# A change to a kernel

A Trainium2 kernel in raw Bass. Each change is traced through the code before it is run; then its result is given, and at the end why.

## The inputs

From the reference program:

~~~python
kernel_name = 'mk_cond_seq_d2_seqx_r2_dc1fb7'
~~~

The reference program's inputs, by name, type and shape:

~~~text
x: float32 [8, 512, 512]
condB_vol: float32 [8]
itok_B_34_63: int32 [8]
fside_Bx16xSxS_0: float32 [8, 16, 512, 512]
mask_Bx1xSxS_bk0: bool [8, 1, 512, 512]
L0_cond_w1: float32 [512, 2048]
L0_cond_b1: float32 [2048]
L0_cond_w2: float32 [2048, 512]
L0_cond_b2: float32 [512]
L0_cond_pd_w: float32 [512, 4]
L0_cond_pd_b: float32 [4]
L0_cond_vqc_w: float32 [2, 4, 3]
L0_cond_pu_w: float32 [4, 512]
L0_cond_pu_b: float32 [512]
L0_cond_q_scale: float32 [1]
L0_cond_ln_g: float32 [512]
L0_cond_ln_b: float32 [512]
L1_cond_W_ada: float32 [512, 1024]
L1_cond_b_ada: float32 [1024]
L1_cond_Wq: float32 [512, 512]
L1_cond_bq: float32 [512]
L1_cond_Wk: float32 [512, 512]
L1_cond_bk: float32 [512]
L1_cond_Wv: float32 [512, 512]
L1_cond_bv: float32 [512]
L1_cond_Wo: float32 [512, 512]
L1_cond_bo: float32 [512]
L1_cond_W1: float32 [512, 2048]
L1_cond_b1: float32 [2048]
L1_cond_W2: float32 [2048, 512]
L1_cond_b2: float32 [512]
L1_cond_g2: float32 [512]
L1_cond_beta2: float32 [512]
~~~

## The kernel

This version passes the check below. Parts that the changes do not touch are left out, as marked.

~~~python
from contextlib import ExitStack
import numpy as np
import concourse.bass as bass
from concourse import mybir
F32 = mybir.dt.float32
F32R = mybir.dt.float32r
BF16 = mybir.dt.bfloat16
U8 = mybir.dt.uint8
I32 = mybir.dt.int32
ALU = mybir.AluOpType
ACT = mybir.ActivationFunctionType
AX = mybir.AxisListType
P = 128
B, S, D, F, H = 8, 512, 512, 2048, 16
HD = D // H
KT = D // P
TT = S // P
FT = F // P
WIRES, LAYERS = 4, 2
DIM = 2 ** WIRES
# ... lines 21 to 38 left out
def wait_apart(eng, passed, *waits):
    for sem, value in waits:
        eng.wait_ge(sem, value)
    eng.sem_inc(passed, 1)
class Chain:
    def __init__(self, eng, sem):
        self.eng, self.sem, self.base, self.n = eng, sem, 0, 0
    def at(self, base):
        self.base, self.n = base, 0
    def step(self, ins):
        self.n += 1
        ins.then_inc(self.sem, 1)
    def wait(self):
        self.eng.wait_ge(self.sem, self.base + self.n)
    def __call__(self, ins):
        self.step(ins)
        self.wait()
class Setup:
    LOADS = 11
    def __init__(self, nc, ctx, take, keep, t, consts, scratch, banks, w_pass, ada_row, ampt, prob):
        sb = lambda n, s, d=F32: take(f"su_{n}", s, d)
        sem = lambda n: ctx.enter_context(nc.semaphore(f"su_{n}"))
        NV = LAYERS * WIRES * DIM + 4
# ... lines 62 to 69 left out
        self.vw = sb("vw", [DIM, LAYERS * WIRES * 3])
        self.vcoef, self.vprod = sb("vcoef", [DIM, 2, LAYERS * WIRES * 3]), sb("vprod", [DIM, 2, LAYERS * WIRES * 3])
# ... lines 72 to 75 left out
        self.zs = sb("zs", [2 * DIM + WIRES, 3, 2 * DIM])[2 * DIM:, :, :]
        self.s_in, self.ident_in, self.wada_in, self.bada_in, self.chain, self.reduced, self.sines, self.sigmoid, \
            self.silu, self.gates_set, self.circuit_mm, self.circuit_set, self.ada_mm, self.ada_rows, self.stored = map(sem, (
                "in", "ident_in", "wada_in", "bada_in", "chain", "reduced", "sines", "sigmoid",
                "silu", "gates_set", "circuit_mm", "circuit_set", "ada_mm", "ada_rows", "stored"))
    def load_ident(self, sp):
        sp.dma_start(self.keep.ident[:, :], self.consts["ident"]).then_inc(self.ident_in, 16)
    def load(self, sp):
        t, c = self.t, self.consts
        loads = [
            (self.freq[:, :], c["freqs"]), (self.voff[:, :], c["voff"]), (self.vcoef[:, :, :], c["vcoef"]),
            *((self.zs[:, i, :], c["zsign"]) for i in range(3)),
            (self.steps_i[:, :], t["itok_B_34_63"].partition_broadcast(P)),
            (self.vol[:, :], t["condB_vol"].partition_broadcast(P)),
            (self.qs[:, :], t["L0_cond_q_scale"].partition_broadcast(P)),
            (self.vw[:, :], t["L0_cond_vqc_w"].rearrange("l w a -> (l w a)").partition_broadcast(DIM)),
# ... lines 92 to 96 left out
        sp.dma_start(self.ada.rearrange("p a n -> p (a n)"), t["L1_cond_b_ada"].partition_broadcast(B)).then_inc(self.bada_in, 16)
    def load_wada(self, sp, half):
        if half == 1:
            sp.wait_ge(self.ada_mm, 1)
        src = self.t["L1_cond_W_ada"].rearrange("(k p) n -> p k n", p=P)[:, :, half * D:(half + 1) * D]
# ... lines 102 to 106 left out
    def reduce_angle(self, link, ang, off, turns):
        nc = self.nc
        link(nc.vector.tensor_tensor(turns, ang, off, ALU.add))
        link(nc.vector.tensor_scalar(turns, turns, INV_2PI, None, ALU.mult))
        link(nc.vector.tensor_scalar(turns, turns, ROUND, None, ALU.add))
        link(nc.vector.tensor_scalar(turns, turns, ROUND, None, ALU.subtract))
        for c in (C1, C2, C3):
            link(nc.vector.scalar_tensor_tensor(ang, turns, -c, ang, ALU.mult, ALU.add))
        link(nc.vector.tensor_tensor(ang, ang, off, ALU.add))
        return nc.vector.tensor_scalar(ang, ang, PI_BELOW, -PI_BELOW, ALU.min, ALU.max)
    def choices(self, dve, link):
# ... lines 118 to 120 left out
        link(nc.vector.tensor_scalar(keep.take_f[:, :], keep.take_q[:, :], -1.0, 1.0, ALU.mult, ALU.add))
        link(nc.vector.scalar_tensor_tensor(self.qs[:, :], self.qs[:, :], -1.0, self.qs[:, :], ALU.mult, ALU.max))
        link(nc.vector.tensor_scalar(keep.q_factor[:, :], keep.take_q[:, :], self.qs[:, 0:1], None, ALU.mult))
    def embedding_angles(self, dve, link):
        nc = self.nc
        link(nc.vector.tensor_copy(self.steps[:, :], self.steps_i[:, :]))
        link(nc.vector.tensor_scalar(self.steps[:, :], self.steps[:, :], 4000.0 / 100.0, None, ALU.mult))
        for k in range(KT):
            link.step(nc.vector.tensor_scalar(self.ang[:, k, :], self.steps[:, :], self.freq[:, k % 2:k % 2 + 1], None, ALU.mult))
        link.step(nc.vector.memset(self.off[:, 0:2, :], 0.0))
        link(nc.vector.memset(self.off[:, 2:4, :], PI / 2))
        self.reduce_angle(link, self.ang[:, :, :], self.off[:, :, :], self.turns[:, :, :]).then_inc(self.reduced, 1)
    def circuit_phases(self, dve, link):
        nc, vang = self.nc, self.vang
        n = LAYERS * WIRES * DIM
        theta = self.vw[:, :].rearrange("p (g a) -> p g a", a=3)[:, :, 1:2].to_broadcast([DIM, LAYERS * WIRES, DIM])
        link.step(nc.vector.tensor_scalar(vang[:, 0:n].rearrange("p (g b) -> p g b", b=DIM), theta, 0.5, None, ALU.mult))
        for c in range(2):
            link(nc.vector.tensor_tensor(self.vprod[:, c, :], self.vcoef[:, c, :], self.vw[:, :], ALU.mult))
        for c in range(2):
            for d in range(2):
                link(nc.vector.tensor_reduce(vang[:, n + 2 * c + d:n + 2 * c + d + 1], self.vprod[:, c, :], AX.X, ALU.add))
        self.reduce_angle(link, vang[:, :], self.voff[:, :], self.vturn[:, :]).then_inc(self.reduced, 1)
    def gate_products(self, dve, link):
        nc = self.nc
        n = LAYERS * WIRES * DIM
        dve.wait_ge(self.sines, 2)
        g = self.vsin[:, 0:n].rearrange("p (l u v b) -> p l u v b", l=LAYERS, u=2, v=2)
        for l in range(LAYERS):
            link(nc.vector.tensor_tensor(self.pair[:, l, :, :], g[:, l, :, 0, :], g[:, l, :, 1, :], ALU.mult))
        link(nc.vector.tensor_tensor(self.gates[:, :, :], self.pair[:, :, 0, :], self.pair[:, :, 1, :], ALU.mult))
        for c in range(2):
            nc.vector.tensor_scalar(self.rot2[:, c, :], self.gates[:, 1, :], self.vsin[:, n + 1 - c:n + 2 - c], None, ALU.mult)\
                .then_inc(self.gates_set, 1)
    def embedding_silu(self, dve):
        dve.wait_ge(self.sigmoid, 1)
        self.nc.vector.tensor_tensor(self.sig[:, :, :], self.sig[:, :, :], self.sine[:, :, :], ALU.mult).then_inc(self.silu, 1)
    def circuit_out(self, dve, link):
        nc, keep, part = self.nc, self.keep, self.part
        n = LAYERS * WIRES * DIM
# ... lines 161 to 163 left out
        link.step(nc.vector.tensor_scalar(part[:, 0, :], im, sin_b, None, ALU.mult))
        link(nc.vector.tensor_scalar(part[:, 1, :], im, cos_b, None, ALU.mult))
        for i in range(3):
            for column, phase, op in ((0, cos_b, ALU.subtract), (1, sin_b, ALU.add)):
                nc.vector.scalar_tensor_tensor(keep.circuit[:, i, column * DIM:(column + 1) * DIM], re, phase, part[:, column, :],
                                               ALU.mult, op).then_inc(self.circuit_set, 1)
# ... lines 170 to 173 left out
    def ada_out(self, dve, link, half):
        nc, ada = self.nc, self.ada
        dve.wait_ge(self.bada_in, 16)
        dve.wait_ge(self.ada_mm, half + 1)
        bank = self.banks[1 - half][0:B, :]
        if half == 0:
            link(nc.vector.tensor_tensor(ada[:, 0, :], bank, ada[:, 0, :], ALU.add))
            nc.vector.tensor_scalar(ada[:, 0, :], ada[:, 0, :], 1.0, None, ALU.add).then_inc(self.ada_rows, 1)
        else:
            nc.vector.tensor_tensor(ada[:, 1, :], bank, ada[:, 1, :], ALU.add).then_inc(self.ada_rows, 1)
# ... lines 184 to 191 left out
    def circuit_products(self, pe, p_out):
        nc = self.nc
        pe.wait_ge(self.gates_set, 2)
        pe.wait_ge(p_out, 1)
# ... lines 196 to 199 left out
    def ada_product(self, pe, half):
# ... lines 201 to 205 left out
        mm.then_inc(self.ada_mm, 1)
# ... lines 207 to 213 left out
KB = 1024
class Memory:
    def __init__(self, nc):
        self.nc = nc
    def at(self, start, name, shape, dtype=F32):
        with ExitStack() as ctx:
            if start:
                ctx.enter_context(self.nc.sbuf_tensor(f"before_{name}", [P, start], U8))
            return ctx.enter_context(self.nc.sbuf_tensor(name, shape, dtype))
    def run(self, start, end):
        here = [start]
        def take(name, shape, dtype=F32):
# ... lines 226 to 232 left out
XTH, XTL, XRES = 128 * KB, 136 * KB, 144 * KB
XIN, W_PASS, ROWS = 152 * KB, 160 * KB, 168 * KB
HIDDEN, STACK = 176 * KB, 188 * KB
ROW, PUB_ROW, PD, PT = 192 * KB, 196 * KB, 198 * KB, 200 * KB
SETUP, SMALL, COLUMNS = 202 * KB, 204 * KB, 204 * KB + 832
def ffn_stage(nc, ctx, mem, banks, small, keep, t, table, scratch, l0, out):
    L = "L0" if l0 else "L1"
# ... lines 240 to 243 left out
    at = lambda start, n, s, d=F32: mem.at(start, f"{L}_{n}", s, d)
    sem = lambda n: ctx.enter_context(nc.semaphore(f"{L}_{n}"))
    w1h, w1l = at(W1H, "w1h", [P, FT // TT, KT, TT * P], F32R), at(W1L, "w1l", [P, FT // TT, KT, TT * P], F32R)
    w2h, w2l = at(W2H, "w2h", [P, FT, D], F32R), at(W2L, "w2l", [P, FT, D], F32R)
    xin, xres, w_pass = at(XIN, "xin", [P, TT, D]), at(XRES, "xres", [P, TT, D]), at(W_PASS, "w_pass", [P, TT, D])
    xth, xtl = keep.xth, keep.xtl
    hid = [at(HIDDEN + i * 2 * KB, f"hid{i}", [P, S]) for i in range(2)]
    hh = [at(HIDDEN + (4 + i * 2) * KB, f"hh{i}", [P, S], F32R) for i in range(2)]
    hl = [at(HIDDEN + (8 + i * 2) * KB, f"hl{i}", [P, S], F32R) for i in range(2)]
    row, b2r = at(ROW, "row", [P, D]), at(ROW + 2 * KB, "b2r", [P, D])
    gain, offset = at(ROWS, "gain", [P, D]), at(ROWS + 2 * KB, "offset", [P, D])
    b1c = small("L0_b1c", [P, FT]) if l0 else at(COLUMNS, "b1c", [P, FT])
    stat, mv, power, rstd, shift = keep.stat, keep.mv, keep.power, keep.rstd, keep.shift
    turn, acc, misc = banks[0:2], banks[2:6], banks[6:8]
    consts_in, w_hi, w_lo = map(sem, ("consts_in", "w_hi", "w_lo"))
    x_in, xres_in, stored = map(sem, ("x_in", "xres_in", "stored"))
    turned, xt_hi, xt_lo = map(sem, ("turned", "xt_hi", "xt_lo"))
    h_mm, h_act, h_hi, h_lo, y_mm, y_out = map(sem, ("h_mm", "h_act", "h_hi", "h_lo", "y_mm", "y_out"))
    row_added, n_var, n_rstd, n_shift, normed = map(sem, ("row_added", "n_var", "n_rstd", "n_shift", "normed"))
    gained, affine_done, dve_chain = map(sem, ("gained", "affine_done", "dve_chain"))
    passed_dve, passed_pe = sem("passed_dve"), sem("passed_pe")
    if l0:
        pub_row = at(PUB_ROW, "pub_row", [P, D])
# ... lines 267 to 273 stand in the diff
        pdw, pdb = at(COLUMNS, "pdw", [P, KT, WIRES]), small("L0_pdb", [P, WIRES])
        angle, cos_sin = keep.angle, keep.cos_sin
        take = mem.run(SETUP, SMALL)
        pairs = take("L0_pairs", [P, 2, TT, 4])
        amp = keep.amp
        setup = Setup(nc, ctx, take, keep, t, table, scratch, misc, w_pass, ada_row, prob[0:WIRES, :], ampt)
        pd_set, p_mm, pt_out, p_turned, p_out, p_sig, halved, cs_out, amp_out, amp_turned, ampt_out, state_mm, \
            prob_hi, prob_out, up_mm, up_added, row_set, ada_in = map(sem, (
                "pd_set", "p_mm", "pt_out", "p_turned", "p_out", "p_sig", "halved", "cs_out", "amp_out", "amp_turned",
                "ampt_out", "state_mm", "prob_hi", "prob_out", "up_mm", "up_added", "row_set", "ada_in"))
    else:
        consts2_in = sem("consts2_in")
        gain0, offset0 = at(XTL, "gain0", [P, D]), at(XTL + 2 * KB, "offset0", [P, D])
        xin0 = at(W2H + 24 * KB, "xin0", [P, TT, D])
    across = lambda n: t[n].partition_broadcast(P)
    g, o = across("L0_cond_ln_g" if l0 else "L1_cond_g2"), across("L0_cond_ln_b" if l0 else "L1_cond_beta2")
    columns = (b1c[:, :], b1.rearrange("(m p) -> p m", p=P))
    wide = [(b2r[:, :], b2.partition_broadcast(P)), (gain[:, :], g), (offset[:, :], o)]
    if l0:
        urgent = [columns, (pdw[:, :, :], t["L0_cond_pd_w"].rearrange("(k p) n -> p k n", p=P))]
        consts = wide + [(pub_row[:, :], across("L0_cond_pu_b")), (pdb[:, :], across("L0_cond_pd_b"))]
# ... lines 295 to 307 left out
    w_in = [] if l0 else [sem(f"w_in{c}") for c in range(CH)]
# ... lines 309 to 311 left out
    if not l0:
        passed = [at((W2H, HIDDEN + 8 * KB, W2H + 8 * KB)[c], f"passing{c}", [P, TT, D]) for c in range(EARLY)]
        passing = passed + [(xres, w_pass)[c % 2] for c in range(EARLY, CH)]
    x_count = lambda b: (b - AHEAD) * KT
    if l0:
# ... lines 317 to 319 left out
        ring = [at((W_PASS, XRES)[i // TT] + i % TT * 2 * KB, f"ring{i}", [P, KT, P]) for i in range(2 * TT)]
        ring_in = [sem(f"ring_in{i}") for i in range(2 * TT)]
        x0_in = [sem(f"x0_in{k}") for k in range(KT)]
        urgent_in = sem("urgent_in")
# ... lines 324 to 334 left out
    def on_sync(sp):
# ... lines 336 to 343 left out
        def load_x(b):
            sp.dma_start(xin[:, :, :], rows(x_src[b])).then_inc(x_in, 16)
        def batch(b, first, last, ahead=None):
            if not last and (l0 or not first):
                sp.wait_ge(turned, x_count(b) + KT)
                load_x(b + 1)
            if l0 and last:
                ahead()
            if not first:
                store(b - 1)
                sp.wait_ge(stored, b * 16)
            else:
                sp.wait_ge(w_lo, len(pieces) if l0 else CH)
# ... lines 357 to 362 stand in the diff
                             scratch["ada"][b].partition_broadcast(P)).then_inc(ada_in, 16)
        def start(ahead):
            def body(b, first, last):
                batch(b, first, last, ahead)
            def load_piece(n):
                sp.dma_start(piece(n)[3], piece(n)[0]).then_inc(ring_in[n % len(ring)], 16)
            setup.load_ident(sp)
            for k in range(KT):
                cut = slice(k * P, (k + 1) * P)
                sp.dma_start(xin[:, :, cut], rows(x_src[0])[:, :, cut]).then_inc(x0_in[k], 16)
                if k == 1:
                    load_piece(0)
# ... lines 375 to 380 left out
            setup.load(sp)
# ... lines 382 to 388 left out
            setup.load_wada(sp, 0)
            each_batch(sp, body)
        def early(part):
            if part == 0:
                sp.dma_start(xin0[:, :, :], rows(x_src[0])).then_inc(x_in, 16)
# ... lines 394 to 418 left out
    def on_gpsimd(pool):
# ... lines 420 to 422 left out
        def norm_tile(buf, n, i, g, o):
            pool.wait_ge(normed, n * TT + i + 1)
            nc.gpsimd.tensor_tensor(buf[:, i, :], buf[:, i, :], g, ALU.mult).then_inc(gained, 1)
            pool.wait_ge(gained, n * TT + i + 1)
            nc.gpsimd.tensor_tensor(buf[:, i, :], buf[:, i, :], o, ALU.add).then_inc(affine_done, 1)
# ... lines 428 to 435 left out
        def body(b, first, last):
            if l0 and not first:
                tail(b - 1)
            if not l0 and not last:
                norm(xin, b + 1, gain[:, :], offset[:, :])
            pool.wait_ge(xres_in, b * 16 + 16)
            if l0:
                pool.wait_ge(row_set, b + 1)
            for i in range(TT):
                nc.gpsimd.tensor_tensor(xres[:, i, :], xres[:, i, :], (row if l0 else b2r)[:, :], ALU.add)\
                    .then_inc(row_added, 1)
# ... lines 447 to 468 left out
    def on_scalar(act):
# ... lines 470 to 485 left out
        def norm(buf, n):
            for i in range(TT):
                norm_tile(buf, n, i)
        def turn_out_of(b, k):
            act.wait_ge(turned, x_count(b) + k + 1)
            nc.scalar.activation(xth[:, k, :], turn[k % 2][:, :], ACT.Copy).then_inc(xt_hi, 1)
        def turn_out(b):
            for k in range(KT):
                turn_out_of(b, k)
        def run(beside=None):
            def body(b, first, last):
# ... lines 497 to 504 stand in the diff
                        act.wait_ge(h_lo, b * FT + m - 1)
                    if l0 and first and m == 0:
                        act.wait_ge(urgent_in, 16 * len(urgent))
                    nc.scalar.activation(hid[m % 2][:, :], turn[m % 2][:, :], func, bias=b1c[:, m:m + 1]).then_inc(h_act, 1)
                    if l0 and first and m == 1:
                        inputs()
                    if l0 and first and m < 7:
                        for n in range(4 * m + 4, 4 * m + 8):
                            round_piece(n)
                    if not l0 and first and m in SPLITS:
                        split_weights(SPLITS[m])
                    if l0 and first and m == 4:
                        setup.take_sines(act)
                    if l0 and first and m == 5:
                        setup.take_sigmoid(act)
# ... lines 520 to 523 left out
                    if l0 and m == 5:
                        act.wait_ge(p_out, b + 1)
                        nc.scalar.activation(angle[:, :, :], angle[:, :, :], ACT.Sigmoid).then_inc(p_sig, 1)
# ... lines 527 to 536 left out
                    if not l0 and not last and m == 8:
                        norm(xin, b + 1)
# ... lines 539 to 552 left out
    def on_vector(dve):
        link = Chain(dve, dve_chain)
        setup_link = Chain(dve, setup.chain) if l0 else None
        def split(c, k):
            _, hi, lo = chunks[c]
            dve.wait_ge(w_hi, KT * c + k + 1)
            ins = nc.vector.tensor_tensor(lo[:, k, :], passing[c][:, k, :], hi[:, k, :].bitcast(F32), ALU.subtract)
# ... lines 560 to 568 left out
        def norm_stats(buf, n):
            for i in range(TT):
                link.step(nc.vector.bn_stats(stat[:, i, :], buf[:, i, :]))
            wait_apart(dve, passed_dve, (dve_chain, link.base + link.n))
            for i in range(TT):
                link.step(nc.vector.bn_aggr(mv[:, i, :], stat[:, i, :]))
            link.wait()
            nc.vector.tensor_scalar(mv[:, :, 1], mv[:, :, 1], EPS, None, ALU.add).then_inc(n_var, 1)
        def norm_shift(n):
            dve.wait_ge(n_rstd, n + 1)
            nc.vector.scalar_tensor_tensor(shift[:, :], mv[:, :, 0], -1.0, rstd[:, :], ALU.mult, ALU.mult)\
# ... lines 580 to 585 left out
            for k in range(KT):
                turn_out_of(b, k)
        def circuit_row(b, first):
            if not first:
                dve.wait_ge(row_added, b * TT)
            link(nc.vector.tensor_scalar(row[:, :], b2r[:, :], keep.take_f[:, bass.ds(b, 1)], None, ALU.mult))
            nc.vector.scalar_tensor_tensor(row[:, :], pub_row[:, :], keep.q_factor[:, bass.ds(b, 1)], row[:, :],
                                           ALU.mult, ALU.add).then_inc(row_set, 1)
        def circuit_inputs(b):
            dve.wait_ge(p_turned, b + 1)
            halves = misc[1][:, 0:TT * 2 * WIRES].rearrange("p (t a w) -> p t w a", t=TT, a=2)
            link(nc.vector.tensor_reduce(angle[:, :, :], halves, AX.X, ALU.add))
# ... lines 598 to 603 stand in the diff
            nc.vector.tensor_scalar(cos_sin[:, 0, :, :], cos_sin[:, 1, :, :], -1.0, PI / 2, ALU.mult, ALU.add)\
                .then_inc(halved, 1)
        def circuit_amplitudes(b):
            dve.wait_ge(cs_out, b + 1)
            for h in range(2):
                for i in range(2):
                    one = cos_sin[:, i, :, 2 * h:2 * h + 1].to_broadcast([P, TT, 2])
                    two = cos_sin[:, :, :, 2 * h + 1].rearrange("p c t -> p t c")
                    link(nc.vector.tensor_tensor(pairs[:, h, :, 2 * i:2 * i + 2], one, two, ALU.mult))
            for i in range(4):
                ins = nc.vector.tensor_tensor(amp[:, :, 4 * i:4 * i + 4],
                                              pairs[:, 0, :, i:i + 1].to_broadcast([P, TT, 4]),
                                              pairs[:, 1, :, :], ALU.mult)
# ... lines 617 to 621 left out
        def circuit_add(b, i):
            dve.wait_ge(up_mm, b * TT + i + 1)
            dve.wait_ge(row_added, b * TT + i + 1)
            nc.vector.scalar_tensor_tensor(xres[:, i, :], misc[i % 2][:, :], keep.q_factor[:, bass.ds(b, 1)],
                                           xres[:, i, :], ALU.mult, ALU.add).then_inc(up_added, 1)
        def setup_step(m):
            if m == 1:
                setup.choices(dve, setup_link)
                setup.embedding_angles(dve, setup_link)
            if m == 2:
                setup.circuit_phases(dve, setup_link)
            if m == 5:
                setup.gate_products(dve, setup_link)
            if m == 6:
                setup.embedding_silu(dve)
                dve.wait_ge(consts_in, 16 * len(consts))
                circuit_row(0, True)
            if m == 7:
                setup.circuit_out(dve, setup_link)
            if m == 9:
                setup.ada_out(dve, setup_link, 0)
            if m == 11:
                setup.ada_out(dve, setup_link, 1)
        def run(beside=None):
            if l0:
                for k in range(KT):
                    turn_out_of(0, k)
                    if k == 1:
                        rest_of_piece(0)
                rest_of_piece(1)
                dve.wait_ge(urgent_in, 16 * len(urgent))
                link(nc.vector.memset(pd_zero[:, :, :], 0.0))
                link(nc.vector.tensor_copy(pd[:, :, :], pd_zero[:, :, :]))
                link(nc.vector.tensor_copy(pd[:, :, 0:WIRES], pdw[:, :, :]))
                nc.vector.tensor_tensor(pd[:, :, WIRES:2 * WIRES], pdw[:, :, :], pd[:, :, 0:WIRES].bitcast(F32),
                                        ALU.subtract).then_inc(pd_set, 1)
                rest_of_piece(2)
                rest_of_piece(3)
# ... lines 660 to 667 stand in the diff
                if l0 and not first:
                    circuit_row(b, first)
                for m in range(FT):
                    dve.wait_ge(h_act, b * FT + m + 1)
                    if not (first and m < 2):
                        dve.wait_ge(y_mm, b * FT + m - 1)
                    nc.vector.tensor_copy(hh[m % 2][:, :], hid[m % 2][:, :]).then_inc(h_hi, 1)
                    dve.wait_ge(h_hi, b * FT + m + 1)
                    nc.vector.tensor_tensor(hl[m % 2][:, :], hid[m % 2][:, :], hh[m % 2][:, :].bitcast(F32), ALU.subtract)\
                        .then_inc(h_lo, 1)
                    if l0 and first and m < 7:
                        for n in range(4 * m + 4, 4 * m + 8):
# ... lines 680 to 682 left out
                    if l0 and first:
                        setup_step(m)
                    if l0 and not first:
                        if m == 0:
                            dve.wait_ge(y_out, b * TT)
                            norm_stats(xres, 2 * b - 2)
                        if m == 2:
                            norm_shift(2 * b - 2)
                        if m == 5:
                            dve.wait_ge(affine_done, b * 2 * TT - TT)
                            norm_stats(xres, 2 * b - 1)
# ... lines 694 to 701 stand in the diff
                            circuit_amplitudes(b)
                        if m == 11:
                            circuit_halves(b)
                        if m >= 12:
                            circuit_add(b, m - 12)
                    if not l0 and not last:
                        if m == 5:
                            dve.wait_ge(x_in, b * 16 + 32)
                            norm_stats(xin, b + 1)
                        if m == 7:
                            norm_shift(b + 1)
# ... lines 713 to 717 left out
                for i in range(TT):
                    if l0:
                        dve.wait_ge(up_added, b * TT + i + 1)
                        nc.vector.scalar_tensor_tensor(xres[:, i, :], acc[i][:, :], keep.take_f[:, bass.ds(b, 1)],
                                                       xres[:, i, :], ALU.mult, ALU.add).then_inc(y_out, 1)
                    else:
                        dve.wait_ge(row_added, b * TT + i + 1)
                        nc.vector.tensor_tensor(xres[:, i, :], acc[i][:, :], xres[:, i, :], ALU.add).then_inc(y_out, 1)
                assert link.n == links, (link.n, links)
# ... lines 727 to 733 left out
        def first_stats():
            dve.wait_ge(x_in, 16)
# ... lines 736 to 738 left out
    def on_tensor(pe):
        def turn_in(b, k, ahead, buf=xin, x_ready=None):
            if k == 0 and (ahead or not l0):
                if x_ready:
                    x_ready()
                elif l0:
                    pe.wait_ge(x_in, b * 16)
                else:
                    pe.wait_ge(affine_done, b * TT + TT)
            if ahead and k < 2:
# ... lines 749 to 751 left out
            if l0 and not ahead:
# ... lines 753 to 762 left out
            split_product(pe, turn[m % 2][:, :], [(w1h[:, c, k, cut], w1l[:, c, k, cut], xth[:, k, :], xtl[:, k, :])
                                                  for k in range(KT)]).then_inc(h_mm, 1)
        def down(b, m, first):
            if first and (l0 or m % TT == 0):
                pe.wait_ge(w_lo, ready(1, m))
            pe.wait_ge(h_lo, b * FT + m + 1)
            if m == 0 and not first:
                pe.wait_ge(y_out, b * TT)
            for i in range(TT):
                cut = slice(i * P, (i + 1) * P)
                pe.matmul(acc[i][:, :], hh[m % 2][:, cut], w2h[:, m, :], start=m == 0, stop=False)
                pe.matmul(acc[i][:, :], hl[m % 2][:, cut], w2h[:, m, :], start=False, stop=False)
# ... lines 775 to 789 stand in the diff
                mm.then_inc(amp_turned, 1)
            if m == 11:
                wait_apart(pe, passed_pe, (ampt_out, b + 1))
                pe.matmul(misc[1][0:6 * DIM, :], keep.circuit[:, :, :].rearrange("p i j -> p (i j)"), ampt,
                          start=True, stop=True)\
                    .then_inc(state_mm, 1)
            if m >= 12:
                i = m - 12
                if i == 0:
                    pe.wait_ge(prob_out, b + 1)
                if i == 0 and first:
                    pe.wait_ge(setup.ada_rows, 2)
                if i >= 2:
                    pe.wait_ge(up_added, b * TT + i - 1)
                pe.matmul(misc[i % 2][:, :], stack[:, i * P:(i + 1) * P], keep.zpu[:, :], start=True, stop=True)\
                    .then_inc(up_mm, 1)
        def setup_step(m):
            if m == 6:
                setup.circuit_products(pe, p_out)
            if m == 8:
                pe.wait_ge(setup.circuit_set, 7)
                setup.ada_product(pe, 0)
            if m == 10:
                pe.wait_ge(setup.ada_rows, 1)
            if m == 11:
                setup.ada_product(pe, 1)
        def run(beside=None, x_after=None, x_ready=None):
            def inputs():
                for k in range(KT):
                    pe.matmul(misc[0][:, :], pd[:, k, :], xth[:, k, :], start=k == 0, stop=False)
                    mm = pe.matmul(misc[0][:, :], pd[:, k, :], xtl[:, k, :], start=False, stop=k == KT - 1)
                mm.then_inc(p_mm, 1)
# ... lines 822 to 830 stand in the diff
                    pe.wait_ge(xt_lo, x_count(b) + KT)
                for m in range(FT):
                    up(b, m, first)
                    if l0 and first and m == 1:
                        pe.wait_ge(pd_set, 1)
                        inputs()
                    if not l0 and first:
                        beside(m)
                    if m >= 2:
                        down(b, m - 2, first)
                    if l0:
                        circuit(b, m, first)
# ... lines 843 to 845 left out
                    for k in (2 * half, 2 * half + 1):
                        if not last:
                            turn_in(b + 1, k, True)
                        elif l0:
                            turn_in(b + 1, k, True, x_after, x_ready)
                    down(b, FT - 2 + half, first)
            if l0:
                pe.wait_ge(setup.ident_in, 16)
                for k in range(KT):
                    turn_in(0, k, False)
            each_batch(pe, body)
        return {"run": run}
# ... lines 858 to 864 stand in the diff
    with eng.Fori(0, (B - 2) // 2) as i:
        body(i * 2 + 1, 1, False, False)
        body(i * 2 + 2, 0, False, False)
    body(B - 1, (B - 1) % 2, False, True)
def attention_stage(nc, ctx, mem, banks, small, keep, t, scratch, ffn0, ffn1):
    GROUP, BLOCKS, PHASES = 4, H // 4 * TT, H // 4
    UNITS, PHASE, SLOTS = GROUP * BLOCKS, GROUP * TT, 16
    QH, QL, KH, KL = range(4)
    KEYS = {0: (1, 1), 4: (2, 0), 5: (2, 1), 6: (3, 0), 7: (3, 1), 10: (4, 0), 11: (4, 1), 15: (5, 0)}
    OUTS = {1: (0,), 2: (1,), 3: (2, 3)}
    VALUES = {9: 0, 12: 1, 13: 2, 14: 3}
    TURNS, LAST_TURNS = {5: 0, 6: 1, 8: 3}, {9: 0, 10: 1, 11: 2, 12: 3}
# ... lines 877 to 880 left out
    at = lambda start, n, s, d=F32: mem.at(start, f"at_{n}", s, d)
    sem = lambda n: ctx.enter_context(nc.semaphore(f"at_{n}"))
    weight = {n: (at(W1H + i * 8 * KB, f"w{n}h", [P, KT, D], F32R), at(W1L + i * 8 * KB, f"w{n}l", [P, KT, D], F32R))
              for i, n in enumerate("kqvo")}
    xin0, xin8, xres = at(W2H, "xin0", [P, TT, D]), at(W2H + 24 * KB, "xin8", [P, TT, D]), at(XRES, "xres", [P, TT, D])
    xin = [at((W_PASS, XIN)[i] + 4 * KB, f"xin{i + 1}", [P, 2, D]) for i in range(2)]
    nat = [at(W2H + (8 + 8 * i) * KB, f"nat{i}", [P, 4, S], F32R) for i in range(2)]
    v = [at(W2H + 24 * KB, "v0", [P, KT, D]), at(ROWS, "v1", [P, KT, D])]
    bias = at(W2L, "bias", [P, SLOTS, S])
    xth = [keep.xth, at(W2H, "xth1", [P, KT, S], F32R)]
    xtl = [keep.xtl, at(HIDDEN + 8 * KB, "xtl1", [P, KT, S], F32R)]
    cth, ctl = at(W_PASS, "cth", [P, KT, S], F32R), at(XIN, "ctl", [P, KT, S], F32R)
    mask8, mask = at(PUB_ROW, "mask8", [P, TT, S], U8), at(ROW, "mask", [P, TT, S], BF16)
    pt = at(HIDDEN, "pt", [P, GROUP, KT, P])
    over_by, normal = at(PT, "over_by", [P, S]), at(SETUP, "normal", [P, S])
# ... lines 896 to 899 left out
    bor = at(PD, "bor", [P, D])
    turn, score, gen, ctx_ps = banks[0:2], banks[2:6], banks[6], banks[7]
    s0, s1 = ffn0["sems"], ffn1["sems"]
    consts_in, w_hi, w_lo, bq_set = map(sem, ("consts_in", "w_hi", "w_lo", "bq_set"))
    w_in = [sem(f"w_in{i}") for i in range(4)]
    x_in, xres_in, stored, mask_in, mask_set = map(sem, ("x_in", "xres_in", "stored", "mask_in", "mask_set"))
    bias_in = [[sem(f"bias_in{r}{i}") for i in range(2)] for r in range(4)]
    masked, score_mm, scored, exped, turned, pt_even, pt_odd, pv_mm = map(sem, (
        "masked", "score_mm", "scored", "exped", "turned", "pt_even", "pt_odd", "pv_mm"))
    x_mm, nat_mm, v_mm, o_mm, over_mm = map(sem, ("x_mm", "nat_mm", "v_mm", "o_mm", "over_mm"))
    xt_hi, xt_lo, nat_hi, nat_lo, v_out, o_out, over_out = map(sem, (
        "xt_hi", "xt_lo", "nat_hi", "nat_lo", "v_out", "o_out", "over_out"))
    inv_set, spread_set, normed, ct_hi, ct_lo, res_ready = map(sem, (
        "inv_set", "spread_set", "normed", "ct_hi", "ct_lo", "res_ready"))
    passed_dve, passed_sp = sem("passed_dve"), sem("passed_sp")
    columns = lambda n: t[f"L1_cond_{n}"].rearrange("(m p) -> p m", p=P)
    consts = [(bqc[:, :], columns("bq")), (bkc[:, :], columns("bk")), (bvc[:, :], columns("bv")),
              (bor[:, :], t["L1_cond_bo"].partition_broadcast(P))]
    passing = [at((XIN, W_PASS, XIN, W_PASS)[c], f"passing{c}", [P, KT, D]) for c in range(4)]
# ... lines 919 to 921 left out
    def following(b, m, last):
        if m + 1 < BLOCKS:
            return b, m + 1
        return None if last else (b + 1, 0)
    def sync(sp, f0, f1):
        def load_weights(c):
            sp.dma_start(passing[c][:, :, :], chunks[c][0]).then_inc(w_in[c], 16)
        def load_bias(b, m, i):
            tile, u = divmod(m, TT)
            h = GROUP * tile + 2 * i
            src = t["fside_Bx16xSxS_0"][b, h:h + 2, u * P:(u + 1) * P, :].rearrange("h p n -> p h n")
            sp.dma_start(bias[:, m % 4 * 4 + 2 * i:m % 4 * 4 + 2 * i + 2, :], src).then_inc(bias_in[m % 4][i], 16)
# ... lines 934 to 942 stand in the diff
            sp.dma_start(mask8[:, :, :], rows(t["mask_Bx1xSxS_bk0"][0, 0])).then_inc(mask_in, 16)
            sp.wait_ge(s0["y_mm"], (B - 1) * FT + TT)
            sp.dma_start(xin0[:, :, :], rows(scratch["x1"][0])).then_inc(x_in, 16)
            for i in range(2):
                load_bias(0, 0, i)
            sp.wait_ge(w_lo, 1)
            load_weights(2)
        f0["start"](ahead)
        for m in range(1, 4):
            sp.wait_ge(s0["y_mm"], (B - 1) * FT + TT * (m + 1))
            for i in range(2):
# ... lines 954 to 957 left out
        def body(b, odd, first, last):
            for m in range(BLOCKS):
# ... lines 960 to 967 left out
                if m == 4 and not last:
# ... lines 969 to 972 left out
                    for i in range(2):
                        sp.dma_start(xin[i][:, :, :], rows(scratch["x1"][b + 1])[:, 2 * i:2 * i + 2, :]).then_inc(x_in, 16)
# ... lines 975 to 979 left out
                if m == 9:
                    if first:
                        sp.wait_ge(s0["stored"], 16 * B)
# ... lines 983 to 1005 left out
    def gpsimd(pool, f0, f1):
        def add_mask(b, m):
            if m < TT:
                pool.wait_ge(mask_set, b * TT + m + 1)
            for j in range(GROUP):
# ... lines 1011 to 1013 left out
                nc.gpsimd.tensor_tensor(tile, tile, mask[:, m % TT, :], ALU.add).then_inc(masked, 1)
        def body(b, odd, first, last):
            for m in range(BLOCKS):
# ... lines 1017 to 1026 left out
                if m == 13:
                    pool.wait_ge(xres_in, b * 16 + 16)
                    for i in range(TT):
                        nc.gpsimd.tensor_tensor(xres[:, i, :], xres[:, i, :], bor[:, :], ALU.add).then_inc(res_ready, 1)
# ... lines 1031 to 1040 left out
    def scalar(act, f0, f1):
# ... lines 1042 to 1053 left out
        def values(b, odd, i, bank, rows_done=False):
            act.wait_ge(v_mm, b * TT + i + 1)
            if rows_done:
                act.wait_ge(s0["affine_done"], B * 2 * TT)
# ... lines 1058 to 1064 left out
        def turn_out(b, m, j, first):
# ... lines 1066 to 1068 left out
            nc.scalar.activation(pt[:, j, :, :].rearrange("p k q -> p (k q)"), turn[0][:, :], ACT.Copy).then_inc(pt_even, 1)
# ... lines 1070 to 1095 left out
        def body(b, odd, first, last):
            for m in range(BLOCKS):
# ... lines 1098 to 1115 left out
                after = following(b, m, last)
# ... lines 1117 to 1149 left out
    def vector(dve, f0, f1):
        def split(c, k):
            _, hi, lo = chunks[c]
            dve.wait_ge(w_hi, KT * c + k + 1)
            if c == 1:
                ins = nc.vector.scalar_tensor_tensor(lo[:, k, :], passing[c][:, k, :], Q_SCALE, hi[:, k, :].bitcast(F32),
                                                     ALU.mult, ALU.subtract)
            else:
                ins = nc.vector.tensor_tensor(lo[:, k, :], passing[c][:, k, :], hi[:, k, :].bitcast(F32), ALU.subtract)
            if k == KT - 1:
                ins.then_inc(w_lo, 1)
        def set_mask(b, u, first):
            if u == 0:
                dve.wait_ge(mask_in, b * 16 + 16)
            if first:
                dve.wait_ge(s0["row_added"], B * TT)
            else:
                dve.wait_ge(masked, b * UNITS - UNITS + GROUP * (BLOCKS - TT + u + 1))
            nc.vector.tensor_scalar(mask[:, u, :], mask8[:, u, :], MASKED, None, ALU.mult).then_inc(mask_set, 1)
# ... lines 1169 to 1171 left out
        def nat_lo_of(b, tile, query, bank):
            dve.wait_ge(nat_hi, nat_count(b, tile, query))
            hi, lo = (QH, QL) if query else (KH, KL)
            nc.vector.scalar_tensor_tensor(nat[tile % 2][:, lo, :], bank[:, :], (bqc if query else bkc)[:, tile:tile + 1],
                                           nat[tile % 2][:, hi, :].bitcast(F32), ALU.add, ALU.subtract).then_inc(nat_lo, 1)
        def output(b, i, bank):
            dve.wait_ge(o_mm, b * TT + i + 1)
            dve.wait_ge(res_ready, b * TT + i + 1)
            nc.vector.tensor_tensor(xres[:, i, :], bank[:, :], xres[:, i, :], ALU.add).then_inc(o_out, 1)
        def scores(b, m, j):
            n = GROUP * m + j
            slot = n % SLOTS
            wait_apart(dve, passed_dve, (masked, b * UNITS + n + 1), (score_mm, b * UNITS + n + 1))
            nc.vector.tensor_tensor_reduce(bias[:, slot, :], score[j][:, :], bias[:, slot, :], -1.0, -MASKED,
                                           ALU.add, ALU.min, neg_top[:, slot:slot + 1]).then_inc(scored, 1)
        def turn_out(b, m, j, first):
# ... lines 1188 to 1190 left out
            nc.vector.tensor_copy(pt[:, j, :, :].rearrange("p k q -> p (k q)"), turn[1][:, :]).then_inc(pt_odd, 1)
        def inverse(b, phase, alone=False):
# ... lines 1193 to 1197 left out
            nc.vector.tensor_copy(spread, inv[:, :].unsqueeze(2).to_broadcast([P, PHASE, HD])).then_inc(spread_set, 1)
        def normalize(b, phase):
            dve.wait_ge(pv_mm, b * BLOCKS + TT * phase + TT)
            dve.wait_ge(over_out, b * PHASES + phase + 1)
            nc.vector.tensor_tensor(normal[:, :], ctx_ps[:, :], over_by[:, :], ALU.mult).then_inc(normed, 1)
        def context_lo(b, phase):
            dve.wait_ge(ct_hi, b * PHASES + phase + 1)
            nc.vector.scalar_tensor_tensor(ctl[:, phase, :], normal[:, :], bvc[:, phase:phase + 1],
                                           cth[:, phase, :].bitcast(F32), ALU.add, ALU.subtract).then_inc(ct_lo, 1)
        def beside(m):
# ... lines 1208 to 1210 left out
            if m == 8:
                dve.wait_ge(consts_in, 16 * len(consts))
                nc.vector.tensor_scalar(bqc[:, :], bqc[:, :], Q_SCALE, None, ALU.mult).then_inc(bq_set, 1)
# ... lines 1214 to 1223 left out
        def body(b, odd, first, last):
            for m in range(BLOCKS):
                phase, u = divmod(m, TT)
                after = following(b, m, last)
# ... lines 1228 to 1289 left out
    def tensor(pe, f0, f1):
# ... lines 1291 to 1297 left out
        def turn_x(b, k, bank, last=False):
            if k == 0 and last:
                pe.wait_ge(s1["affine_done"], TT)
            elif k == 0:
                pe.wait_ge(x_in, b * 32 + 16)
            for i in range(TT):
                tile = xin8[:, i, :] if last else xin[i // 2][:, i % 2, :]
# ... lines 1305 to 1333 left out
        def scores(b, m, first=False):
# ... lines 1335 to 1346 left out
        def context(b, odd, m, first):
# ... lines 1348 to 1354 left out
            for k in range(KT):
                for j in range(GROUP):
                    h = GROUP * tile + j
                    mm = pe.matmul(ctx_ps[j * HD:(j + 1) * HD, u * P:(u + 1) * P], v[odd][:, k, h * HD:(h + 1) * HD],
                                   pt[:, j, k, :], start=k == 0, stop=k == KT - 1)
# ... lines 1360 to 1418 left out
        f0["run"](x_after=xin0, x_ready=lambda: pe.wait_ge(x_in, 16))
        pe.wait_ge(s0["xt_lo"], B * KT + KT)
        pe.wait_ge(s0["up_added"], B * TT)
# ... lines 1422 to 1431 left out
        pe.wait_ge(s0["y_out"], B * TT)
# ... lines 1433 to 1435 left out
        def body(b, odd, first, last):
            for m in range(BLOCKS):
                after = following(b, m, last)
# ... lines 1439 to 1467 left out
class Keep:
    def __init__(self, nc, ctx):
# ... lines 1470 to 1472 left out
        self.zpu = ctx.enter_context(nc.sbuf_tensor("zpu", [6 * DIM, D], F32R))
# ... lines 1474 to 1477 left out
    def place(self, mem, small):
        self.xth, self.xtl = mem.at(XTH, "xth", [P, KT, S], F32R), mem.at(XTL, "xtl", [P, KT, S], F32R)
# ... lines 1480 to 1482 left out
        self.angle, self.cos_sin = small("angle", [P, TT, WIRES]), small("cos_sin", [P, 2, TT, WIRES])
        self.inv = self.angle[:, :, :].rearrange("p t w -> p (t w)")
        self.neg_top = self.cos_sin[:, 0, :, :].rearrange("p t w -> p (t w)")
        self.amp = self.sums[:, :].rearrange("p (t n) -> p t n", n=DIM)
def build(nc, t, consts, out):
    scratch = {"x1": nc.dram_tensor("x1_scratch", (B, S, D), F32, kind="Internal").ap(),
               "x2": nc.dram_tensor("x2_scratch", (B, S, D), F32, kind="Internal").ap(),
               "ada": nc.dram_tensor("ada_scratch", (B, 2 * D), F32, kind="Internal").ap()}
# ... lines 1491 to 1496 left out
        first = ffn_stage(nc, ctx, mem, banks, small, keep, t, consts, scratch, True, scratch["x1"])
        last = ffn_stage(nc, ctx, mem, banks, small, keep, t, consts, scratch, False, out)
# ... lines 1499 to 1515 left out
def circuit_constants():
    bit = lambda i, w: i >> (WIRES - 1 - w) & 1
    def permuted(l):
        to = []
        for i in range(DIM):
            v = [bit(i, w) for w in range(WIRES)]
            for c in range(WIRES):
                if v[c]:
                    v[(c + l + 1) % WIRES] ^= 1
            to.append(sum(x << (WIRES - 1 - w) for w, x in enumerate(v)))
# ... lines 1526 to 1529 left out
    voff = np.zeros((DIM, LAYERS * WIRES * DIM + 4), np.float64)
    vcoef = np.zeros((DIM, 2, LAYERS * WIRES * 3), np.float64)
    for k in range(DIM):
        for w in range(WIRES):
            for i in range(DIM):
                voff[k, w * DIM + i] = entry[bit(from1[k], w), bit(i, w)]
                voff[k, (WIRES + w) * DIM + i] = entry[bit(i, w), bit(k, w)]
            vcoef[k, 0, w * 3 + 2] = 0.5 if bit(from1[k], w) else -0.5
            vcoef[k, 0, (WIRES + w) * 3] = 0.5 if bit(k, w) else -0.5
            vcoef[k, 1, w * 3] = 0.5 if bit(k, w) else -0.5
        n = LAYERS * WIRES * DIM
        ones = bin(k).count("1")
        voff[k, n:] = [0.0, np.pi / 2, -np.pi / 2 * ones, np.pi / 2 - np.pi / 2 * ones]
    sign = np.array([[1.0 - 2.0 * bit(to2[j], w) for j in range(DIM)] for w in range(WIRES)])
    return voff, vcoef, np.concatenate([sign, sign], axis=1)
def constants():
    voff, vcoef, zsign = circuit_constants()
    half = D // 2
# ... lines 1548 to 1554 left out
def kernel(**inputs):
# ... lines 1556 to 1559 left out
    for name in _INS:
        a = np.ascontiguousarray(inputs[name])
# ... lines 1562 to 1566 left out
    out = nc.dram_tensor("out", (B, S, D), F32, kind="ExternalOutput").ap()
# ... lines 1568 to 1570 left out
~~~

## The check

Each version is built for the chip and then run in the instruction-level simulator with its race detector on. The run must end, and the outputs must be finite and agree with the reference within bounds. A version can fail by a data race, a semaphore race, a deadlock, NaN or inf, wrong values, a read of memory that it has not written, or a refusal by the build. The simulator fills memory that was never written with NaN and refuses most reads of bytes that still belong to an earlier tile. The race detector takes semaphore waits and drains, with what follows from them, as order. Queue order serves between TensorE's matmuls and transposes, except in the row-tile case below; on another engine it does not order a compute instruction's write after an earlier compute instruction's read, whatever the distance. It also counts as data races, when nothing orders them, two engines on one PSUM bank and 32-partition quadrant, reads included; two matmuls from different row tiles of one tiling mode into one bank and quadrant; and two Pool instructions in which different Q7 cores both read or both write the same 16 partitions, the cores being counted from each operand's start partition. A wait on an engine's compute instruction covers its earlier compute instructions. Most reads of SBUF or PSUM bytes last written under another tensor's name are refused, padding included.

## Change 1, to the kernel above

~~~diff
--- before.py
+++ after.py
@@ -267,7 +267,9 @@
         ada_row = at(ROWS + 4 * KB, "ada_row", [P, 2, D])
         pd = at(PD, "pd", [P, KT, P], F32R)
         pd_zero = row[:, :].rearrange("p (k n) -> p k n", k=KT)
-        pt = at(PT, "pt", [2 * WIRES, S])
+        pt, unused = at(PT, "pt", [2 * WIRES, S]), at(PT, "unused", [P, S])
+        pd_across = at(W_PASS, "pd_across", [P, D, WIRES])
+        pd_in = sem("pd_in")
         amp_prob = at(STACK, "amp_prob", [4 * DIM, S])
         ampt, prob = amp_prob[0:DIM, :], amp_prob[2 * DIM:4 * DIM, :]
         stack = at(STACK + 2 * KB, "stack", [6 * DIM, S], F32R)
@@ -357,6 +359,9 @@
             sp.dma_start(xres[:, :, :], rows(x_src[b])).then_inc(xres_in, 16)
             if l0 and first:
                 setup.load_wada(sp, 1)
+                sp.wait_ge(setup.ada_mm, 2)
+                across_all = t["L0_cond_pd_w"].rearrange("d w -> (d w)").partition_broadcast(P)
+                sp.dma_start(pd_across[:, :, :].rearrange("p d w -> p (d w)"), across_all).then_inc(pd_in, 16)
                 setup.store_rows(sp)
             if l0:
                 sp.dma_start(ada_row[:, :, :].rearrange("p a n -> p (a n)"),
@@ -497,8 +502,6 @@
                 def inputs():
                     act.wait_ge(p_mm, b + 1)
                     nc.scalar.activation(pt[:, :], misc[0][0:2 * WIRES, :], ACT.Copy).then_inc(pt_out, 1)
-                if l0 and not first:
-                    inputs()
                 for m in range(FT):
                     act.wait_ge(h_mm, b * FT + m + 1)
                     if not (first and m < 2):
@@ -598,6 +601,19 @@
             link(nc.vector.tensor_tensor(angle[:, :, :], angle[:, :, :],
                                          pdb[:, :].unsqueeze(1).to_broadcast([P, TT, WIRES]), ALU.add))
             nc.vector.tensor_scalar(angle[:, :, :], angle[:, :, :], 10.0, -10.0, ALU.min, ALU.max).then_inc(p_out, 1)
+        def next_inputs(b, i):
+            if i == 0:
+                wait_apart(dve, passed_dve, (x_in, b * 16), (pd_in, 16))
+            for w in range(WIRES):
+                if i or w:
+                    wait_apart(dve, passed_dve, (dve_chain, link.base + link.n))
+                link.step(nc.vector.tensor_tensor_reduce(unused[:, :], xin[:, i, :], pd_across[:, :, w], 1.0, 0.0, ALU.mult, ALU.add,
+                                                         angle[:, i, w:w + 1]))
+            if i == TT - 1:
+                link.wait()
+                link(nc.vector.tensor_tensor(angle[:, :, :], angle[:, :, :],
+                                             pdb[:, :].unsqueeze(1).to_broadcast([P, TT, WIRES]), ALU.add))
+                nc.vector.tensor_scalar(angle[:, :, :], angle[:, :, :], 10.0, -10.0, ALU.min, ALU.max).then_inc(p_out, 1)
         def circuit_angles(b):
             dve.wait_ge(p_sig, b + 1)
             link(nc.vector.tensor_scalar(cos_sin[:, 1, :, :], angle[:, :, :], PI, 0.5, ALU.mult, ALU.mult))
@@ -660,8 +676,10 @@
             ahead = link.n
             def body(b, first, last):
                 if l0:
-                    links = 1 + 2 + 1 + 4 + (0 if first else 4 * TT)
-                    link.at(ahead if first else ahead + 8 + (b - 1) * (8 + 4 * TT))
+                    following = 0 if last else TT * WIRES + 1
+                    links = 1 + (2 if first else 0) + 1 + 4 + (0 if first else 4 * TT) + following
+                    rest = TT * WIRES + 1
+                    link.at(ahead if first else ahead + 8 + rest + (b - 1) * (6 + 4 * TT + rest))
                 else:
                     links = 0 if last else 2 * TT
                     link.at(ahead + b * 2 * TT)
@@ -694,8 +712,11 @@
                         if m == 6:
                             norm_shift(2 * b - 1)
                     if l0:
-                        if m == 3:
+                        if m == 3 and first:
                             circuit_inputs(b)
+                        start = 12 if first else 8
+                        if start <= m < start + TT and not last:
+                            next_inputs(b + 1, m - start)
                         if m == 5:
                             circuit_angles(b)
                         if m == 7:
@@ -775,15 +796,15 @@
                 mm = pe.matmul(acc[i][:, :], hh[m % 2][:, cut], w2l[:, m, :], start=False, stop=m == FT - 1)
             mm.then_inc(y_mm, 1)
         def circuit(b, m, first):
-            if m == 2:
-                if not first:
-                    pe.wait_ge(up_added, b * TT)
-                wait_apart(pe, passed_pe, (pt_out, b + 1))
+            if m == 2 and first:
+                pe.wait_ge(pt_out, 1)
                 for i in range(TT):
                     mm = pe.transpose(misc[1][:, i * 2 * WIRES:(i + 1) * 2 * WIRES], pt[:, i * P:(i + 1) * P],
                                       keep.ident[0:2 * WIRES, 0:2 * WIRES])
                 mm.then_inc(p_turned, 1)
             if m == 9:
+                if not first:
+                    pe.wait_ge(up_added, b * TT)
                 pe.wait_ge(amp_out, b * 4 + 4)
                 for i in range(TT):
                     mm = pe.transpose(misc[0][0:DIM, i * P:(i + 1) * P], amp[:, i, :], keep.ident[:, :])
@@ -822,9 +843,6 @@
             def body(b, first, last):
                 if l0:
                     pe.wait_ge(xt_lo, b * KT + KT)
-                    if not first:
-                        pe.wait_ge(up_added, b * TT)
-                        inputs()
                 elif first:
                     x_ready()
                 else:
@@ -858,7 +876,7 @@
     sems = {n: s for n, s in (("turned", turned), ("xt_lo", xt_lo), ("y_mm", y_mm), ("y_out", y_out), ("h_act", h_act),
                               ("stored", stored), ("affine_done", affine_done), ("w_lo", w_lo), ("x_in", x_in))}
     if l0:
-        sems.update(row_set=row_set, row_added=row_added, p_mm=p_mm, up_added=up_added, ada_mm=setup.ada_mm)
+        sems.update(row_set=row_set, row_added=row_added, p_out=p_out, up_added=up_added)
     return {"sync": on_sync, "gpsimd": on_gpsimd, "scalar": on_scalar, "vector": on_vector, "tensor": on_tensor, "sems": sems}
 def each_pair(eng, body):
     body(0, 0, True, False)
@@ -934,9 +952,8 @@
         def ahead():
             sp.wait_ge(s0["turned"], B * KT)
             load_weights(0)
-            sp.wait_ge(s0["ada_mm"], 2)
+            sp.wait_ge(s0["p_out"], B)
             load_weights(1)
-            sp.wait_ge(s0["p_mm"], B)
             for dst, src in consts:
                 sp.dma_start(dst, src).then_inc(consts_in, 16)
             sp.wait_ge(s0["row_set"], B)
~~~

### Trace

1. The diff, hunk by hunk.
- Buffers: `unused` [P,S] at PT (2 KB, shares bytes with `pt`), `pd_across` [P,512,4] at W_PASS (8192 bytes, 160 to 168 KB, the span of `w_pass`), semaphore `pd_in`.
- Sync, first batch: wait `ada_mm` >= 2, then the DMA into `pd_across`.
- ACT: per-batch `inputs()` removed for later batches (`p_mm`, `pt_out`, `misc[0]`).
- DVE: new `next_inputs` (`xin`, `pd_across`, `unused`, `angle`, `dve_chain`, `p_out`).
- DVE: chain bases and `links` recounted.
- DVE: `circuit_inputs` only for the first batch; `next_inputs(b + 1, ·)` at m 12..15 in batch 0, m 8..11 later.
- PE: transposes of `pt` only in batch 0; the `up_added` wait moves to m == 9.
- PE: per-batch `inputs()` and its `up_added` wait removed.
- Exports and attention `ahead`: `p_out` replaces `p_mm` and `ada_mm`.

2. Are the operands legal? `tensor_tensor_reduce(out, in0, in1, 1.0, 0.0, mult, add, accum)` has the argument order of the attention call. `xin[:, i, :]` is [128,512], `pd_across[:, :, w]` is [128,512] with step 4 elements, `unused` is [128,512], the accumulator output is [128,1], all fp32 in SBUF from partition 0. No two inputs start in different quadrants. W_PASS plus 8 KB ends at ROWS, and PT plus 2 KB ends at SETUP. Legal.

3. Values. The old path multiplied `xin` transposed by `pd_w` split in two parts, and took tokens `i*P + p` back into `angle[:, i, :]`. The new path sums x[token, d] * w[d, wire] in fp32 into `angle[p, i, w]`. The broadcast of "(d w)" into "p (d w)" gives exactly `pd_across[p, d, w]`. Bias and clamp are the same lines. Values agree.

4. Is `pd_across` free of `w_pass` users when written? Sync issues `load_wada(sp, 1)`, then `sp.wait_ge(setup.ada_mm, 2)`. `ada_mm` is raised by the last matmul of each `ada_product`, so both halves are consumed. That wait also covers the second load's arrival through the product's own input wait. The readers wait `pd_in` 16, the full count. Overwriting: `load_weights(1)` in `ahead` writes W_PASS after `p_out` >= B. `p_out` gets 1 from `circuit_inputs(0)` and 7 from `next_inputs(1..7)`, total 8 = B. The eighth is raised by the clamp at body 6, m = 11, after all 16 reductions. Closed.

5. Does the new sync wait close a cycle? Sync stops in body 0 until PE m = 11 runs `ada_product(pe, 1)`, whose weights were already issued. DVE needs `pd_in` first at m = 12, and at m = 11 it already waits `ada_mm` 2 in `ada_out`. PE m = 11 needs DVE only through m = 11 at most. No cycle. For later batches DVE at m = 8 of body b waits `x_in` (b+1)*16; that load is the first thing sync does in body b, behind `turned` of batch b, which ends in body b-1. What sync finishes in body b-1 (store b-2, loads of `xres` and `ada_row`) rests on the Pool norm fed by DVE at m 5..6 of that same body. It can get there. At the end, `ahead` waits `p_out` 8, produced in body 6. No deadlock.

6. `xin` values and reuse. `next_inputs(1)` waits 16, `next_inputs(4)` 64, `next_inputs(7)` 112; the loads of batches 1..7 give exactly these. Can `load_x(b+2)` overwrite `xin` while DVE reads it? It waits `turned` = (b+1)*4+4. In bodies 1..6 the reductions end at m = 11, and `turned` for k = 3 follows `down(b, 14)` on PE, which waits `h_lo` of m = 14, later on DVE. In body 0 the tiles i = 2, 3 are read at m 14 and 15, after `h_lo` of m = 14, so that argument fails there.

7. Correcting the cover for body 0: PE's k = 2 transpose reuses `turn[0]`, which DVE must have read for k = 0 of batch 1 in `turn_out`. The wait for it is in a left-out line (749 to 762), as is the call of `turn_out` (713 to 717). DVE's `turn_out_of` needs PE's ahead transposes, which come after `up(b, 15)`. The printed structure puts that call after the m loop, so `xt_lo` would follow all reductions. A bank reuse without that wait would already be a PSUM race in the base. The deciding lines are not printed; nothing printed opposes the order. `load_weights(0)` to XIN waits `turned` 32, which falls under step 6 for body 6.

8. `unused` against `pt`. ACT writes `pt`, PE waits `pt_out` and transposes, `p_turned` rises, and DVE waits `p_turned` in `circuit_inputs(0)` at m = 3. The first write of `unused` is at m = 12. `pt` is not read again, so no read meets another name's bytes. Consecutive writes of `unused`: each reduction except i = w = 0 has `wait_apart(dve, passed_dve, (dve_chain, link.base + link.n))`, and the last one of a batch is waited by `link.wait()`. Write after write is ordered.

9. `angle`. DVE reads it in `circuit_angles(b)` at m = 5 with `link(...)`, which waits for completion. ACT's in-place Sigmoid is covered by `p_sig` b+1. The overwrite comes at m = 8 or 12. The bias add follows `link.wait()`, the clamp follows a linked add, and ACT of the next batch waits `p_out` b+2. A clean handoff. `pdb` was waited at m = 6 of batch 0 through `consts_in`.

10. Chain counts. Batch 0: 1 row + 2 inputs + 1 angles + 4 pairs + 17 = 25; base for b = 1 is ahead + 8 + 17. Middle: 1 + 1 + 4 + 16 + 17 = 39; stride 6 + 16 + 17 = 39. Last: 22, with `following` = 0, and the assert agrees. Batch 4's base is ahead + 25 + 117. The tail after the last batch is in lines 727 to 733, not printed; going on from `link.base + link.n` is right, while a base fixed in the old numbers would not be. That stays unseen.

11. What did the removed waits protect? PE's `up_added` at the body's start guarded `misc[0]` and `misc[1]`; the first writes there are now at m = 9 and 11, behind `pe.wait_ge(up_added, b * TT)`. DVE's `p_turned` wait also followed PE reads of `amp` and `stack`, but `circuit_add` of the previous batch waits `up_mm`, which covers all earlier PE work. ACT's `p_mm` wait is replaced for `ampt` reuse by `h_mm` of the current batch, later on PE than the state matmul. Acc banks keep the `y_out` wait.

12. `ahead` constants: `bor` lands on PD. `pd` is last read by batch 0's `inputs()`, and `p_mm`, `pt_out`, `p_turned`, `p_out` form a chain, so `p_out` >= 8 covers it. Other destinations are in left-out lines 896 to 899. `pdw` was read only before `pd_set`. No printed user of `s0["p_mm"]` or `s0["ada_mm"]` remains.

13. Weighing: no printed line gives a certain fault. The riskiest new access is the read of `xin` by DVE at m 14 and 15 of batch 0 against the next `load_x`; `sp.wait_ge(turned, x_count(b) + KT)` closes it through the `turn` bank reuse. The residue is the unseen chain base of the tail, which would show as a data race. The forecast is a pass.

Verdict before the run: it passes the check (chance of passing: 82 in 100).

### Result

The version passed the check. It also gave the right result on a Trainium2 chip.

## Why change 1 passed

A near version failed with a data race:

~~~text
RaceCondition: Single-core race (core 0)
WRITE(L0_unused) without proper synchronization with prior op WRITE(L0_unused) which is DVE instruction #139, but this WRITE is only synchronized with DVE instructions through #137.
Prior Instruction I-4303 : DVE TENSOR_TENSOR_REDUCE out=[dt.float32@L0_unused_set:[[512, 128], [1, 512]], dt.float32@angle_set:[[16, 128], [1, 1]]] in=[dt.float32@L0_xin_set:[[2048, 128], [1, 512]], dt.float32@L0_pd_across_set:[[2048, 128], [4, 512]], 0, 1] isa_opcode=174 verify=True op_name=TENSOR_TENSOR_REDUCE rd1_en=True subdim=0 shape=CustomDveShape.TTSS imm2=0.0 row=1 perf_max=0 stateful=False 
[cut]
~~~

From that version to this one:

~~~diff
--- before.py
+++ after.py
@@ -606,4 +606,6 @@
                 wait_apart(dve, passed_dve, (x_in, b * 16), (pd_in, 16))
             for w in range(WIRES):
+                if i or w:
+                    wait_apart(dve, passed_dve, (dve_chain, link.base + link.n))
                 link.step(nc.vector.tensor_tensor_reduce(unused[:, :], xin[:, i, :], pd_across[:, :, w], 1.0, 0.0, ALU.mult, ALU.add,
                                                          angle[:, i, w:w + 1]))
~~~

`next_inputs` issues sixteen `tensor_tensor_reduce` instructions per batch, and every one writes all of `unused[:, :]`. The rule comes from the near version's message: a second write by the Vector engine to the same bytes must be synchronized with the first, and queue order alone did not count.

The near version used only `link.step(...)` between the reductions of one `i`, which increments `dve_chain` without waiting. Its run stopped at `WRITE(L0_unused)`, whose prior write was instruction #139, while the new write was synchronized only through #137. The prior instruction reads `L0_xin_set` and `L0_pd_across_set` and writes `angle_set`, so it is one of these reductions.

The lines that differ are `if i or w:` and `wait_apart(dve, passed_dve, (dve_chain, link.base + link.n))`. They wait until every counted step so far, the previous reduction included, has completed. The count holds only if `link.at` gives the right base: the first batch has 25 links, a middle one 39, matching `ahead + 8 + rest` and the stride `6 + 4 * TT + rest`. The first reduction of a batch skips the wait; the previous batch's sixteenth is covered by `link.wait()` at `i == TT - 1`.

The trace in hindsight. Step 8 decided it: it names the repeated writes of `unused` and quotes the wait that the near version lacked. Step 10's counts recompute: 25, 39, 22 and base ahead + 142 for batch 4.

Step 11 is right in "DVE's `p_turned` wait also followed PE reads of `amp` and `stack`, but `circuit_add` of the previous batch waits `up_mm`, which covers all earlier PE work": at i = 3 it waits `b * TT + 4`, which covers PE up to and including that batch's last `up_mm` product. The reads of `amp` and `stack` lie before or in it, so the conclusion stands.

Step 7 rested on left-out lines for `turn` bank reuse, steps 10 and 12 for the tail's base and other destinations. The pass settles these doubts for the checker.

To carry over. When several Vector instructions write one throwaway output, check that each is preceded by a wait covering the previous write, and that the chain's base and per-batch counts include the added steps.
